# A change to a kernel

A Trainium2 kernel in raw Bass. Each change is traced through the code before it is run; then its result is given, and at the end why.

## The inputs

From the reference program:

~~~python
kernel_name = 'mk_perceiver_d2_seqx_r4_37ab73'
~~~

The reference program's inputs, by name, type and shape:

~~~text
x: float32 [16, 64, 256]
ctx_1024: float32 [16, 1024, 256]
mask_1x1xSxS2_bk0: bool [1, 1, 64, 1024]
L0_xattn_Wq: float32 [256, 256]
L0_xattn_bq: float32 [256]
L0_xattn_Wk: float32 [256, 256]
L0_xattn_bk: float32 [256]
L0_xattn_Wv: float32 [256, 256]
L0_xattn_bv: float32 [256]
L0_xattn_Wo: float32 [256, 256]
L0_xattn_bo: float32 [256]
L0_attn_Wq: float32 [1024, 256]
L0_attn_Wk: float32 [1024, 256]
L0_attn_Wv: float32 [1024, 256]
L0_attn_Wo: float32 [256, 1024]
L0_attn_q_gamma: float32 [64]
L0_attn_q_beta: float32 [64]
L0_attn_k_gamma: float32 [64]
L0_attn_k_beta: float32 [64]
L0_ffn_weights: float32 [256, 256]
L0_ffn_scale: float32 [256]
L0_ffn_bias: float32 [256]
L1_xattn_Wq: float32 [256, 256]
L1_xattn_bq: float32 [256]
L1_xattn_Wk: float32 [256, 256]
L1_xattn_bk: float32 [256]
L1_xattn_Wv: float32 [256, 256]
L1_xattn_bv: float32 [256]
L1_xattn_Wo: float32 [256, 256]
L1_xattn_bo: float32 [256]
L1_attn_ln1_g: float32 [256]
L1_attn_ln1_b: float32 [256]
L1_attn_ln2_g: float32 [256]
L1_attn_ln2_b: float32 [256]
L1_attn_rms_in_w: float32 [256]
L1_attn_Wq: float32 [256, 256]
L1_attn_Wk: float32 [256, 256]
L1_attn_Wv: float32 [256, 512]
L1_attn_conv_q_w: float32 [256, 4]
L1_attn_conv_k_w: float32 [256, 4]
L1_attn_conv_v_w: float32 [512, 4]
L1_attn_Wa: float32 [256, 4]
L1_attn_dt_bias: float32 [4]
L1_attn_A_log: float32 [4]
L1_attn_Wb: float32 [256, 4]
L1_attn_Wg: float32 [256, 512]
L1_attn_o_norm_w: float32 [128]
L1_attn_Wo: float32 [512, 256]
L1_attn_W2: float32 [256, 256]
L1_attn_b2: float32 [256]
L1_ffn_W1: float32 [8, 256, 1024]
L1_ffn_b1: float32 [8, 1024]
L1_ffn_W2: float32 [8, 1024, 256]
L1_ffn_b2: float32 [8, 256]
L1_ffn_Wr: float32 [256, 8]
L1_ffn_br: float32 [8]
~~~

## The kernel

This version passes the check below. Parts that the changes do not touch are left out, as marked.

~~~python
import concourse.bass as bass
from concourse import mybir
from contextlib import ExitStack, contextmanager
import numpy as np
F32 = mybir.dt.float32
BF16 = mybir.dt.bfloat16
U8 = mybir.dt.uint8
U32 = mybir.dt.uint32
ALU = mybir.AluOpType
ACT = mybir.ActivationFunctionType
AXX = mybir.AxisListType.X
P = 128
B, S, D = 16, 64, 256
# ... lines 14 to 35 left out
WX = D + 4
X_GATE, X_ROW, X_RS, X_NMR = D, D + 1, D + 2, D + 3
# ... lines 38 to 105 left out
def xt_scalar(act, s, banks, xt, scale=None, bias=None):
    for g in range(2):
        for k in range(KC):
            act.wait_ge(s.tp, 4 * (2 * g + k + 1))
            kw = {} if scale is None else dict(scale=scale[:, k:k + 1], bias=bias[:, k:k + 1])
            act.activation(xt[:, k, g * 512:(g + 1) * 512], banks[2 * g + k][:, :],
                           ACT.Copy if scale is None else ACT.Identity, **kw).then_inc(s.xt, 1)
def stage_abc(nc, c):
    with stage_semaphores(nc) as ctx:
# ... lines 115 to 143 left out
        last = sb("last", [P, 1])
# ... lines 145 to 219 left out
        W = sems("d_", "zero cleared loads fill out")
# ... lines 221 to 276 left out
        def _(pool):
# ... lines 278 to 296 left out
            with pool.Fori(0, steps_) as i:
                at = start_of(pool, i // B)
                pool.wait_ge(L["wfree"], i + 1)
                pool.nop(nofuse=True)
# ... lines 301 to 335 left out
        def exps(act, j, p, out_sem):
            for k in range(KC):
                i = act.activation(pr[:, p, j, k, :], s_bank[j][:, k * KW:(k + 1) * KW], ACT.Exp,
                                   bias=nms[:, p, j, k:k + 1], accum_out=rsum[:, p, 2 * j + k:2 * j + k + 1])
            i.then_inc(out_sem, 1)
        def keys_out(act, p, out_sem):
            for k in range(KC):
                i = act.activation(ks[:, p, k, :], k_bank[:, k * KW:(k + 1) * KW], ACT.Identity, bias=c.col("a_bk", k))
# ... lines 344 to 347 left out
        def _(act):
# ... lines 349 to 351 left out
            def rstd(N_, var, lv, rs, n):
                act.wait_ge(N_["mv"], n)
                act.activation(lv, var, ACT.Ln, bias=eps[:, 0:1]).then_inc(N_["lnv"], 1)
            def rstd2(N_, lv, rs, n):
                act.wait_ge(N_["lnv"], n)
                act.activation(rs, lv, ACT.Exp, scale=-0.5).then_inc(N_["rs"], 1)
# ... lines 358 to 367 left out
            with act.Fori(0, count_of(act)) as i:
                act.wait_ge(L["k"], i + 1)
                act.nop(nofuse=True)
                keys_out(act, 0, L["kev"])
                act.wait_ge(L["v"], i + 1)
                act.nop(nofuse=True)
                values_out(act, 0, L["vev"])
                for j in range(4):
                    act.wait_ge(L["nm"], 4 * i + (j + 1))
                    act.nop(nofuse=True)
# ... lines 378 to 406 left out
            def roots(g, ready, mid, done, t):
                act.wait_ge(ready, t + 1)
                act.activation(lss[:, g, :], ss[:, g, :], ACT.Ln, scale=1.0 / DA, bias=eps[:, 0:1]).then_inc(mid, 1)
                act.wait_ge(mid, t + 1)
                act.activation(rss[:, g, :], lss[:, g, :], ACT.Exp, scale=-0.5).then_inc(done, 1)
            def turned(dst, banks, ready, done, gname, bname, t):
                act.wait_ge(ready, t + 1)
                for i in range(2):
                    a = act.activation(dst[:, 4 * i:4 * i + 4, :].rearrange("p a n -> p (a n)"), banks[i][:, :],
                                       ACT.Identity, scale=c.col(gname, 0), bias=c.col(bname, 0))
                a.then_inc(done, 1)
            def fill_out(i):
                act.wait_ge(W["fill"], i + 1)
                src = q_banks[i % 2][:, :]
                if i < 4:
                    act.activation(c.dk[:, i // 2, (i % 2) * 512:(i % 2 + 1) * 512], src, ACT.Identity,
                                   bias=c.col("d_bk", i // 2)).then_inc(W["out"], 1)
# ... lines 424 to 480 left out
        def _(dve):
# ... lines 482 to 562 left out
            with dve.Fori(0, count_of(dve)) as i:
                b, u = i % B, i // B
                dve.wait_ge(L["nmkept"], i + 1)
                dve.nop(nofuse=True)
                for j in range(4):
                    dve.wait_ge(Lsc[j], i + 1)
                    dve.nop(nofuse=True)
# ... lines 570 to 579 left out
                for g in range(3):
                    dve.wait_ge(L["tp"], 3 * i + (g + 1))
                    dve.nop(nofuse=True)
# ... lines 583 to 589 left out
                dve.nop(nofuse=True)
# ... lines 591 to 598 left out
            dve.nop(nofuse=True)
# ... lines 600 to 683 left out
            for t in range(NT + 1):
# ... lines 685 to 703 left out
                if 0 < t <= NT:
                    xs = c.x[:, t - 1, :]
                    dve.wait_ge(U["oproj"], t)
                    dve.tensor_tensor(xs, xs, k_banks[0][:, 0:D], ALU.add).then_inc(U["xout"], 1)
# ... lines 708 to 726 left out
        def _(pe):
# ... lines 728 to 813 left out
            with pe.Fori(0, count_of(pe)) as i:
                pe.wait_ge(L["ct"], 16 * i + 16)
                pe.nop(nofuse=True)
# ... lines 817 to 823 left out
                pe.nop(nofuse=True)
# ... lines 825 to 827 left out
                pe.nop(nofuse=True)
                scores(lambda j, k: qw[32 * j:32 * j + 32, k, :], 0, Lsc)
                for g in range(3):
# ... lines 831 to 833 left out
                    pe.nop(nofuse=True)
# ... lines 835 to 839 left out
                pe.nop(nofuse=True)
# ... lines 841 to 880 left out
            for b in range(1, B):
# ... lines 882 to 916 left out
                if b == 1:
                    pe.wait_ge(L["folded"], steps_ + 1)
                    pe.nop(nofuse=True)
# ... lines 920 to 1080 left out
def stage_d(nc, c):
    with stage_semaphores(nc) as ctx:
# ... lines 1083 to 1157 left out
        def _(act):
# ... lines 1159 to 1161 left out
            def queries_out(t):
                act.wait_ge(z["qproj"], t + 1)
                for k in range(KC):
                    for e in range(2):
                        a = act.activation(qbd[:, t % 2, k, :, e * S:(e + 1) * S],
                                           m_bank[:, 256 + k * P:256 + (k + 1) * P].rearrange("p (b s) -> p b s", s=S),
                                           ACT.Identity, scale=sc4[:, e:e + 1], bias=bq4[:, k, e:e + 1])
# ... lines 1169 to 1179 left out
            def root(n, t):
                act.wait_ge(z["cmv"], n)
                act.activation(lc[:, n - 1:n], w.mv[:, t, 1:2], ACT.Ln, bias=eps[:, 0:1]).then_inc(z["clv"], 1)
                act.wait_ge(z["clv"], n)
                act.activation(w.rs[:, t:t + 1], lc[:, n - 1:n], ACT.Exp, scale=-0.5).then_inc(z["crs"], 1)
# ... lines 1185 to 1192 left out
            for t in range(NT + 3):
# ... lines 1194 to 1207 left out
                if 1 < t < NT + 2:
                    u = t - 2
                    act.wait_ge(z["mv"], u + 1)
                    act.activation(lv[:, u % 2, 0:1], w.mv[:, u, 1:2], ACT.Ln, bias=eps[:, 0:1])
                    act.activation(lv[:, u % 2, 1:2], w.mv[:, u, 1:2], ACT.Ln, scale=1.0 + 1e-5, bias=eps[:, 1:2]
# ... lines 1213 to 1216 left out
                    act.activation(rs[:, u % 2, :], lv[:, u % 2, :], ACT.Exp, scale=-0.5).then_inc(z["rs"], 1)
# ... lines 1218 to 1222 left out
                if 0 < t <= NT:
# ... lines 1224 to 1228 left out
                    for k in range(KC):
                        a = act.activation(ot[:, u % 2, k, :].rearrange("p (b s) -> p b s", s=S), o2[:, :, k * S:(k + 1) * S],
                                           ACT.Identity, bias=c.col("d_bv", k))
                    a.then_inc(z["ot"], 1)
                if 1 < t < NT + 2:
# ... lines 1234 to 1237 left out
                    act.activation(lms[:, u % 2:u % 2 + 1], ms[:, u % 2:u % 2 + 1], ACT.Ln, scale=1.0 / D, bias=eps[:, 2:3]
                                   ).then_inc(z["lms"], 1)
                    act.wait_ge(z["lms"], u + 1)
                    act.activation(rms[:, u % 2:u % 2 + 1], lms[:, u % 2:u % 2 + 1], ACT.Exp, scale=-0.5).then_inc(z["rms"], 1)
        @block.vector
        def _(dve):
# ... lines 1244 to 1278 left out
            for t in range(NT + 3):
# ... lines 1280 to 1297 left out
                if 1 < t < NT + 2:
                    u = t - 2
                    xs = c.x[:, u, :]
                    dve.wait_ge(z["xbo"], u + 1)
                    dve.wait_ge(z["oproj"], u + 1)
                    dve.tensor_tensor(xs, xs, xp_bank[:, 256:512], ALU.add).then_inc(z["xout"], 1)
                    dve.wait_ge(z["xout"], u + 1)
                    dve.bn_stats(w.st[:, u, :], xs).then_inc(z["stats"], 1)
# ... lines 1306 to 1308 left out
                    dve.scalar_tensor_tensor(h0[:, u % 2, :], xs, w.mv[:, u, 0:1], c.row("e_g1"), ALU.subtract, ALU.mult
# ... lines 1310 to 1454 left out
def stage_e(nc, c):
    with stage_semaphores(nc) as ctx:
# ... lines 1457 to 1506 left out
        z = sems("eps proj tap part conv qkv gproj gate gw ab u eb ea re nabs ex den rden zz z2 po lp sp g dec sq ss ssq lrow lrt lsum lss graw rss irk bk rq2 "
                 "irep lc dabc kk kq scan lT aT lm bdz abd y yout zx x xt0 xt xbd vt bv dl de o osq oss oss2 osd orr ors on "
                 "og ogt ogs enc x1 xs st mv ve sd rs xn xtp xtd f2 b2 gel xout w2b cw w2g fst fmv fve flv frs ftp fxt flg lgs nmr ids ew")
# ... lines 1510 to 1534 left out
        def _(pool):
# ... lines 1536 to 1603 left out
            for i, t in enumerate(VT):
                pool.wait_ge(z["x1"], i + 1)
                pool.tensor_tensor(c.x[:, t, :], c.x[:, t, :], x1[:, t, :], ALU.add).then_inc(z["xs"], 1)
        @block.scalar
        def _(act):
# ... lines 1609 to 1611 left out
            act.activation(eb[:, :, :], ab[:, :, 4:8], ACT.Exp, scale=-1.0).then_inc(z["eb"], 1)
# ... lines 1613 to 1615 left out
            def tap(i):
# ... lines 1617 to 1621 left out
                act.activation(cv[:, i % 3, :, :].rearrange("p b s -> p (b s)"), ps[:, at:at + 1024], ACT.Copy,
                               scale=c.col("e_cw", 4 * m + 3)).then_inc(z["tap"], 1)
# ... lines 1624 to 1634 left out
            def inverse_lengths(g, src):
                act.activation(lss[:, g, :, :].rearrange("p t (c n) -> p t c n", c=2), src, ACT.Ln, scale=1.0 if g else 64.0, bias=eps[:, 1 - g:2 - g]).then_inc(z["lss"], 1)
                act.wait_ge(z["lss"], 2 - g)
                act.activation(rss[:, g, :, :], lss[:, g, :, :], ACT.Exp, scale=-1.0 if g else -0.5).then_inc(z["rss"], 1)
# ... lines 1639 to 1667 left out
            act.activation(dec[:, :, :], sp[:, :, :], ACT.Exp, scale=-1.0).then_inc(z["dec"], 1)
            act.activation(irk[:, :, :], lss[:, 1, :, :], ACT.Exp, scale=0.5).then_inc(z["irk"], 1)
# ... lines 1670 to 1717 left out
            def o_root(g):
                act.wait_ge(z["oss2"], g + 1)
                act.activation(osd[:, of_half(g)], oss[:, of_half(g)], ACT.Sqrt, scale=1.0 / VD, bias=eps[:, 0:1]
# ... lines 1721 to 1771 left out
            act.activation(xb[:, :, X_RS:X_RS + 1].rearrange("p t n -> p (t n)"), w.sd[:, :], ACT.Exp, scale=-0.5).then_inc(z["frs"], 1)
        @block.vector
        def _(dve):
# ... lines 1775 to 1913 left out
            def x_out(i):
                t = VT[i]
                dve.wait_ge(z["gel"], i + 1)
                dve.wait_ge(z["xs"], i + 1)
# ... lines 1918 to 1956 left out
            rs = xb[:, :, X_RS:X_RS + 1]
            dve.scalar_tensor_tensor(xb[:, :, X_NMR:X_NMR + 1].rearrange("p t n -> p (t n)"), w.mv[:, :, 0], -1.0,
# ... lines 1959 to 1963 left out
        def _(pe):
# ... lines 1965 to 2061 left out
            with pe.Fori(1, LEVELS - 1) as lv:
                pe.wait_ge(z["lm"], lv + 1)
                for g in range(4):
                    pe.wait_ge(z["x"], 4 * lv + g - 3)
                    pe.nop(nofuse=True)
                    product(Y[g], lm, x_, g).then_inc(z["y"], 1)
                for g in range(4):
                    pe.wait_ge(z["yout"], 4 * lv + g - 3)
                    pe.wait_ge(z["xt"], 4 * lv + g - 3)
                    pe.nop(nofuse=True)
# ... lines 2072 to 2170 left out
def stage_f(nc, c, out):
    with stage_semaphores(nc) as ctx:
# ... lines 2173 to 2175 left out
        slots = c.slots
# ... lines 2177 to 2184 left out
        wr, before, ones, tab, ids = c.f_small
        iota = tab[:, 0:E]
        over = tab[:, E:E + E * NT].rearrange("p (e k) -> p e k", e=E)
        again = tab[:, E + E * NT:E + 2 * E * NT]
        place = tab[:, E + 2 * E * NT:].rearrange("p (s n) -> p s n", s=2)
        lb, sh, ex, cand, hot = (sb(n, [P, NT, E]) for n in "lb sh ex cand hot".split())
        posm, posh = (sb(n, [P, E, NT]) for n in "posm posh".split())
        mx, se, ix = (sb(n, [P, NT]) for n in "mx se ix".split())
        run = sb("run", [P, E * NT])
        cmp_ = sb("cmp", [P, E, NT])
        cnt = sb("cnt", [P, E])
        first = sb("first", [P, E + 1])
        pos = sb("pos", [P, NT])
        posi = sb("posi", [P, NT], U32)
        pick = sb("pick", [P, 2, NT, P])
        ends = sb("ends", [1, E], mybir.dt.int32)
        xs = sb("xs", [P, 4, WX])
        xsn = sb("xsn", [P, D])
        row = sb("row", [P, 1], U32)
        xts = sb("xts", [P, 2, KC, P])
        hb = sb("hb", [P, FC, P])
        yb = sb("yb", [P, D])
        hy = sb("hy", [P, D])
        z = sems("lb mx sh ex se rse cand ix hot tot rank run cmp cnt zero first posa posb posh pos posi pick xn picked ends scattered "
                 "xs0 xs nrm row rows_out xst xts hid act ypr yb2 yb stored")
        s_w = [sem(f"w{e}") for e in range(E)]
        block = ctx.enter_context(nc.Block())
        of_tile = lambda i: xs[:, bass.ds(i % 4, 1), :].rearrange("p b n -> p (b n)")
        def tiles(eng, body):
            eng.wait_ge(z["ends"], 1)
            at = 0
            for e in range(E):
                end = eng.value_load(ends[0:1, e:e + 1], min_val=e + 1, max_val=MAXT)
                with eng.Fori(at, end) as i:
                    body(e, i)
                at = end
            return at
        @block.sync
        def _(sp):
            sp.wait_ge(z["scattered"], 16 * NT)
            sp.dma_start(xs[:, 0:2, :], slots[0:2 * P, :].rearrange("(b p) d -> p b d", p=P)).then_inc(z["xs0"], 16)
            sp.dma_start(xs[:, 2, :], slots[2 * P:3 * P, :]).then_inc(z["xs"], 16)
            sp.wait_ge(z["xs"], 16)
            for e in range(3, E):
                if e > 4:
                    sp.wait_ge(s_w[e - 2], 32)
                sp.dma_start(w1[e], c.d["f_w1"][e, :, :].rearrange("(k p) n -> p k n", p=P)).then_inc(s_w[e], 16)
                sp.dma_start(w2[e], c.d["f_w2"][e, :, :].rearrange("(k p) n -> p k n", p=P)).then_inc(s_w[e], 16)
        @block.gpsimd
        def _(pool):
            pool.sem_inc(z["row"], 1)
            pool.dma_start(b2[:, :], c.d["f_b2"].partition_broadcast(P)).then_inc(z["stored"], 16)
            pool.wait_ge(z["rse"], 1)
            pool.wait_ge(z["posi"], 1)
            for t in range(NT):
                pool.indirect_dma_start(slots, bass.IndirectOffsetOnAxis(ap=posi[:, t:t + 1], axis=0),
                                        xb[:, t, :], None).then_inc(z["scattered"], 16)
            pool.wait_ge(z["xs0"], 16)
            def write(e, i):
                pool.wait_ge(z["nrm"], i + 1)
                pool.nop(nofuse=True)
                pool.wait_ge(z["stored"], i * 16 + 16)
                pool.nop(nofuse=True)
                pool.sem_inc(z["rows_out"], 1)
                pool.tensor_copy(row[:, :], of_tile(i)[:, X_ROW:X_ROW + 1].bitcast(U32)).then_inc(z["row"], 1)
                pool.wait_ge(z["row"], i + 2)
                pool.wait_ge(z["yb"], i + 2)
                pool.nop(nofuse=True)
                pool.indirect_dma_start(out, bass.IndirectOffsetOnAxis(ap=row[:, 0:1], axis=0), yb[:, :], None,
                                        bounds_check=N - 1, oob_is_err=False).then_inc(z["stored"], 16)
            end = tiles(pool, write)
            pool.wait_ge(z["stored"], end * 16 + 16)
            pool.nop(nofuse=True)
        @block.scalar
        def _(act):
            def normed(t0, t1):
                for t in range(t0, t1):
                    act.activation(xn[:, t, :], xb[:, t, 0:D], ACT.Identity, scale=xb[:, t, X_RS:X_RS + 1],
                                   bias=xb[:, t, X_NMR:X_NMR + 1]).then_inc(z["xn"], 1)
            normed(0, 2)
            act.wait_ge(z["sh"], 1)
            act.activation(ex[:, :, :], sh[:, :, :], ACT.Exp).then_inc(z["ex"], 1)
            normed(2, NT)
            act.preload_act_table_set("gelu_and_others")
# ... lines 2269 to 2280 stand in the diff
                act.dma_start(of_tile(i + 3), slots[bass.ds(i * P + 3 * P, P), :]).then_inc(z["xs"], 16)
            def hidden(e, i):
                for m in range(FC):
                    act.wait_ge(z["hid"], i * FC + (m + 1))
                    act.activation(hb[:, m, :], bank[m % 4][:, 0:P], ACT.Gelu, bias=c.col("f_b1", e * FC + m)
                                   ).then_inc(z["act"], 1)
                next_rows(i)
            end = tiles(act, hidden)
            act.wait_ge(z["xs"], end * 16 + 16)
            act.nop(nofuse=True)
        @block.vector
        def _(dve):
            dve.tensor_tensor(lb[:, :, :], lg[:, :, :], c.row("f_br").unsqueeze(1).to_broadcast([P, NT, E]), ALU.add
                              ).then_inc(z["lb"], 1)
            dve.memset(first[:, 0:1], 0.0).then_inc(z["zero"], 1)
            dve.wait_ge(z["lb"], 1)
            dve.reduce_max(mx[:, :], lb[:, :, :], AXX).then_inc(z["mx"], 1)
            dve.wait_ge(z["mx"], 1)
            dve.tensor_tensor(sh[:, :, :], lb[:, :, :], mx[:, :].unsqueeze(2).to_broadcast([P, NT, E]), ALU.subtract
                              ).then_inc(z["sh"], 1)
            dve.wait_ge(z["sh"], 1)
            dve.scalar_tensor_tensor(cand[:, :, :], sh[:, :, :], 0.0, iota.unsqueeze(1).to_broadcast([P, NT, E]),
                                     ALU.is_ge, ALU.mult).then_inc(z["cand"], 1)
            dve.wait_ge(z["cand"], 1)
            dve.tensor_reduce(ix[:, :], cand[:, :, :], AXX, ALU.min).then_inc(z["ix"], 1)
            dve.wait_ge(z["ix"], 1)
            dve.tensor_tensor(hot[:, :, :], cand[:, :, :], ix[:, :].unsqueeze(2).to_broadcast([P, NT, E]),
                              ALU.is_equal).then_inc(z["hot"], 1)
            dve.wait_ge(z["ex"], 1)
            dve.reduce_sum(se[:, :], ex[:, :, :], AXX).then_inc(z["se"], 1)
            dve.wait_ge(z["se"], 1)
            dve.reciprocal(xb[:, :, X_GATE:X_GATE + 1].rearrange("p t n -> p (t n)"), se[:, :]).then_inc(z["rse"], 1)
            dve.wait_ge(z["tot"], 1)
            dve.tensor_tensor_scan(run[:, :], again, bank[7][:, 0:E * NT], 0.0, ALU.mult, ALU.add).then_inc(z["run"], 1)
            dve.wait_ge(z["run"], 1)
            by_expert = run[:, :].rearrange("p (e t) -> p e t", e=E)
            dve.tensor_tensor(cmp_[:, :, :], by_expert[:, :, NT - 1:NT].to_broadcast([P, E, NT]), over,
                              ALU.is_gt).then_inc(z["cmp"], 1)
            dve.wait_ge(z["rank"], 1)
            dve.tensor_tensor(posm[:, :, :], by_expert, bank[5][:, 0:E * NT].rearrange("p (e t) -> p e t", e=E),
                              ALU.add).then_inc(z["posa"], 1)
            dve.wait_ge(z["cmp"], 1)
            dve.reduce_sum(cnt[:, :], cmp_[:, :, :], AXX).then_inc(z["cnt"], 1)
            dve.wait_ge(z["cnt"], 1)
            dve.wait_ge(z["zero"], 1)
            dve.tensor_tensor_scan(first[:, 1:E + 1], ones[:, 0:E], cnt[:, :], 0.0, ALU.mult, ALU.add).then_inc(z["first"], 1)
            dve.wait_ge(z["first"], 1)
            dve.wait_ge(z["posa"], 1)
            dve.scalar_tensor_tensor(posm[:, :, :], first[:, 0:E].unsqueeze(2).to_broadcast([P, E, NT]), float(P),
                                     posm[:, :, :], ALU.mult, ALU.add).then_inc(z["posb"], 1)
            dve.wait_ge(z["posb"], 1)
            dve.tensor_tensor(posh[:, :, :], posm[:, :, :], hot[:, :, :].rearrange("p t e -> p e t"), ALU.mult).then_inc(z["posh"], 1)
            dve.wait_ge(z["posh"], 1)
            dve.reduce_sum(pos[:, :], posh[:, :, :].rearrange("p e t -> p t e"), AXX).then_inc(z["pos"], 1)
            dve.wait_ge(z["pos"], 1)
            dve.tensor_copy(posi[:, :], pos[:, :]).then_inc(z["posi"], 1)
            for s in range(2):
                for g in range(2):
                    half = slice(4 * g, 4 * g + 4)
                    dve.tensor_tensor(pick[:, s, half, :], place[:, s:s + 1, :].to_broadcast([P, 4, P]),
                                      pos[:, half].unsqueeze(2).to_broadcast([P, 4, P]), ALU.is_equal).then_inc(z["pick"], 1)
            dve.tensor_copy(ends[:, :], first[0:1, 1:E + 1]).then_inc(z["ends"], 1)
            for k in range(KC):
                dve.wait_ge(z["picked"], 1)
                m = dve.tensor_copy(xts[:, 0, k, :], bank[4 + 2 * k][:, 0:P])
            m.then_inc(z["xts"], 1)
            dve.wait_ge(z["picked"], 2)
            dve.tensor_copy(xsn[:, :], bank[7][:, 0:D]).then_inc(z["nrm"], 1)
            dve.sem_inc(z["yb"], 1)
            dve.sem_inc(z["yb2"], 1)
            dve.wait_ge(z["stored"], 16)
            def out_(e, i):
                dve.wait_ge(z["xst"], i + 2)
                dve.tensor_scalar(xts[:, bass.ds((i + 1) % 2, 1), :, :].rearrange("p b k n -> p (b k n)"), bank[4][:, 0:D],
                                  1.0, None, ALU.mult).then_inc(z["xts"], 1)
                dve.wait_ge(z["ypr"], i + 1)
                dve.wait_ge(z["yb"], i + 1)
                dve.tensor_tensor(hy[:, :], bank[5][:, 0:D], b2[:, e * D:(e + 1) * D], ALU.add).then_inc(z["yb2"], 1)
                dve.wait_ge(z["yb2"], i + 2)
                dve.wait_ge(z["rows_out"], i + 1)
                dve.nop(nofuse=True)
# ... lines 2362 to 2367 stand in the diff
            warm(pe, c, bank[0][:, 0:P], 14)
            pe.wait_ge(z["hot"], 1)
            by_expert = hot[:, :, :].rearrange("p t e -> p e t")
            pe.matmul(bank[7][:, 0:E * NT].rearrange("p (e t) -> p e t", e=E), ones[:, :], by_expert, start=True, stop=True
                      ).then_inc(z["tot"], 1)
            pe.matmul(bank[5][:, 0:E * NT].rearrange("p (e t) -> p e t", e=E), before[:, :], by_expert, start=True, stop=True
                      ).then_inc(z["rank"], 1)
            warm(pe, c, bank[0][:, 0:P], 22)
            for g in range(2):
                pe.wait_ge(z["pick"], g + 1)
                pe.wait_ge(z["xn"], 4 * g + 4)
                for t in range(4 * g, 4 * g + 4):
                    for k in range(KC):
                        m = pe.matmul(bank[4 + 2 * k][:, 0:P], xn[:, t, k * P:(k + 1) * P], pick[:, 0, t, :], start=(t == 0),
                                      stop=(t == NT - 1))
            m.then_inc(z["picked"], 1)
            for t in range(NT):
                if t % 4 == 0:
                    pe.wait_ge(z["pick"], 3 + t // 4)
                m = pe.matmul(bank[7][:, 0:D], pick[:, 1, t, :], xn[:, t, :], start=(t == 0), stop=(t == NT - 1))
            m.then_inc(z["picked"], 1)
            def turn():
                for k in range(KC):
                    m = pe.transpose(bank[4][:, k * P:(k + 1) * P], xsn[:, k * P:(k + 1) * P], c.ident[:, :])
                m.then_inc(z["xst"], 1)
            def tile(e, i):
                pe.wait_ge(z["xts"], i + 1)
                for m in range(FC):
                    pe.wait_ge(z["act"], i * FC + (m + 1))
                    for kk in range(KC):
                        j = pe.matmul(bank[m % 4][:, 0:P], w1[e][:, kk, m * P:(m + 1) * P],
                                      xts[:, bass.ds(i % 2, 1), kk, :].rearrange("p b n -> p (b n)"),
                                      start=(kk == 0), stop=(kk == KC - 1))
                    j.then_inc(z["hid"], 1)
                pe.wait_ge(z["yb2"], i + 1)
                for m in range(FC):
                    if m == 4:
                        pe.wait_ge(z["nrm"], i + 1)
                        turn()
                    pe.wait_ge(z["act"], i * FC + (m + 5))
                    j = pe.matmul(bank[5][:, 0:D], hb[:, m, :], w2[e][:, m, :], start=(m == 0), stop=(m == FC - 1))
                j.then_inc(z["ypr"], 1)
            def body(e, i):
                if e > 2:
                    pe.wait_ge(s_w[e], 32)
                tile(e, i)
            tiles(pe, body)
def build(nc, d, out):
    ctx = ExitStack()
    with ctx:
        c = Names()
        c.d = d
        c.slots = nc.dram_tensor("slots", ((MAXT + 3) * P, WX), F32, kind="Internal").ap()
        def sb(name, shape, dt=F32):
            return ctx.enter_context(nc.sbuf_tensor(name, shape, dt))
        c.xb = sb("x", [P, NT, WX])
        c.x = c.xb[:, :, 0:D]
        c.xn = sb("xnorm", [P, NT, D])
        c.ident = sb("ident", [P, P])
        c.identb = sb("identb", [P, P], BF16)
        c.eo = sb("evenodd", [P, 2])
        c.cols = sb("cols", [P, NCOLS])
        c.rows = sb("rows", [P, NROWS])
        c.w = Names()
        c.w.st = sb("ln_st", [P, NT, 6])
        c.w.mv = sb("ln_mv", [P, NT, 2])
        c.w.ve = sb("ln_ve", [P, NT])
        c.w.sd = sb("ln_sd", [P, NT])
        c.w.rs = sb("ln_rs", [P, NT])
        c.col = lambda n, i: c.cols[:, COLS[n][0] + i:COLS[n][0] + i + 1]
        c.row = lambda n, i=0, m=None: c.rows[:, ROWS[n][0] + i:ROWS[n][0] + i + (m or ROWS[n][1])]
        c.f_small = [ctx.enter_context(nc.sbuf_tensor(f"f_{n}", shape, dt)) for n, shape, dt in (
            ("wr", [P, KC, E], F32), ("before", [P, P], F32), ("ones", [P, P], F32), ("tab", [P, NTAB_F], F32),
            ("ids", [P, NT], U32))]
        c.lg = sb("logits", [P, NT, E])
        with ExitStack() as held_d:
            def sb_d(name, shape, dt=F32):
                return held_d.enter_context(nc.sbuf_tensor(name, shape, dt))
            c.dk = sb_d("d_k", [P, KC, N])
            c.dv = sb_d("d_v", [P, NT, 2, D])
# ... lines 2448 to 2543 left out
~~~

## The check

Each version is built for the chip and then run in the instruction-level simulator with its race detector on. The run must end, and the outputs must be finite and agree with the reference within bounds. A version can fail by a data race, a semaphore race, a deadlock, NaN or inf, wrong values, a read of memory that it has not written, or a refusal by the build. The simulator fills memory that was never written with NaN and refuses most reads of bytes that still belong to an earlier tile.

## Change 1, to the kernel above

~~~diff
--- before.py
+++ after.py
@@ -2269,12 +2269,6 @@
             act.sem_inc(z["act"], 4)
             act.sem_inc(z["xst"], 1)
             def next_rows(i):
-                act.wait_ge(z["xs"], i * 16 + 16)
-                act.wait_ge(z["xst"], i + 2)
-                act.nop(nofuse=True)
-                a = of_tile(i + 2)
-                act.activation(xsn[:, :], a[:, 0:D], ACT.Identity, scale=a[:, X_RS:X_RS + 1], bias=a[:, X_NMR:X_NMR + 1]
-                               ).then_inc(z["nrm"], 1)
                 act.wait_ge(z["yb"], i + 1)
                 act.wait_ge(z["row"], i + 1)
                 act.nop(nofuse=True)
@@ -2362,6 +2356,11 @@
                 kept = of_tile(i)
                 dve.scalar_tensor_tensor(yb[:, :], hy[:, :], kept[:, X_GATE:X_GATE + 1], kept[:, 0:D], ALU.mult, ALU.add
                                          ).then_inc(z["yb"], 1)
+                dve.wait_ge(z["xs"], i * 16 + 16)
+                dve.nop(nofuse=True)
+                a = of_tile(i + 2)
+                dve.tensor_scalar(xsn[:, :], a[:, 0:D], a[:, X_RS:X_RS + 1], a[:, X_NMR:X_NMR + 1], ALU.mult, ALU.add
+                                  ).then_inc(z["nrm"], 1)
             tiles(dve, out_)
         @block.tensor
         def _(pe):
~~~

### Trace

1. Hunks.
- Hunk 1, ACT `next_rows(i)`: removes `act.wait_ge(z["xs"], i * 16 + 16)`, the wait on `xst` for i + 2, a nop, and the activation that writes `xsn` from `of_tile(i + 2)` and increments `nrm`. The waits on `yb` and `row` and the load of `of_tile(i + 3)` stay.
- Hunk 2, DVE `out_(e, i)`: after the `yb` increment it adds a wait on `xs` for 16i + 16, a nop, and a `tensor_scalar` that writes `xsn` and increments `nrm`.

2. Is the new operand legal? It has one SBUF tensor `a[:, 0:D]`, two fp32 [P, 1] scalars (`X_RS`, `X_NMR`), and an fp32 output of [128, 256]. The Trainium skill (VectorE) allows two pointer scalars when they share a dtype. scale*x + bias becomes x*rs + nmr, the same formula with possible rounding differences. Columns 258 and 259 arrive with the WX = 260 wide row. The value is sound.

3. Does `xsn` get overwritten while PE reads it? `turn()` in tile i reads it and raises `xst`. `act.sem_inc(z["xst"], 1)` makes that value i + 2. `out_(i)` begins with `dve.wait_ge(z["xst"], i + 2)`, before the new write. For i = 0 it waits for 2, for i = 5 for 7. The removed ACT wait is replaced on DVE.

4. Does moving `nrm` make a cycle? It starts at 1 from the `bank[7]` copy. PE tile 0 needs 1 and turns. `out_(0)` gets `xst` 2 and `ypr` 1, then gives `nrm` 2, which PE tile 1 needs at m == 4. In general tile i needs i + 1, given by `out_(i-1)`, which needs only tile i-1. Pool `write(i)` needs `nrm` i + 1, then raises `rows_out`, which `out_(i)` needs. The last `out_(end-1)` needs `xs` at 16*end, and `next_rows(end-2)` issues that load without waiting on it. No cycle follows.

5. Is slot reuse still held? The load of `of_tile(i + 3)` goes into slot (i-1)%4. The kept read of tile i-1 is over when `yb` reaches i + 1, and Pool's row read when `row` does. The new read of tile i-1 as `a` was in `out_(i-3)`, earlier on the same DVE queue and followed through `nrm` by PE work. For i = 1, slot 0 is released by `yb` 2 and `row` 2. The SBUF slots close.

6. What did the removed `xs` wait order on ACT? In the old code the SP load of tile 2 gave 16, and ACT saw 16 before issuing tile 3, then 32 before tile 4. One load at a time incremented `xs`. In the new code `next_rows(0)` waits for `yb` at 1, met by `dve.sem_inc(z["yb"], 1)`, and `row` at 1, met by `pool.sem_inc(z["row"], 1)`. Neither speaks of `xs`.

7. Does a longer path order it? `hidden(0)` waits for `hid`, from PE tile 0's first half. That needs `xts` 1, from `picked` and the DVE copies. The PE wait on `nrm` comes after those `hid` increments, and e = 0 has no `s_w` wait. Nothing there comes from SP, `xs0` or `xs`. The tile 3 load can therefore be issued while SP's tile 2 load is in flight.

8. At i = 1, ACT needs `yb` 2, raised in `out_(0)` before its new wait for `xs` 16. Tile 4's load can also start before `xs` has been seen at 16. In a middle trip, i = 5, `yb` 6 comes in `out_(4)` before its wait for 80; only `out_(3)`'s 64 is behind it. Loads of tiles 6 and 7 may still be open when tile 8 is issued.

9. The Trainium skill (DMA) states that the engines finish independently, and that two in-flight DMAs sharing a semaphore can fill a count before the first has landed. `sp.wait_ge(z["xs"], 16)` and DVE's wait for 16 can therefore be met by increments of tiles 2 and 3 together. The DVE read of `a` is then uncovered as well.

10. Does another ordering go with that wait? SP issues its loads after `scattered` reaches 16*NT. ACT inherited this through `xs` 16. Now its read of `slots[3P:4P]` has no path from the scatters, so a DRAM race is possible too. Final waits on `xs` still count 16*end + 16 correctly.

11. Weighing: values, `xsn` and the cycle question hold. The missing order on ACT breaks `xs`: waits at 16, 32 and later can be met by different loads, on every trip. The `slots` race has the same root and could be named first, but its indirect writes may be timed well clear, whereas the mixed increments recur at each wait. A semaphore race on `xs` is the forecast, with a data race as the near alternative.

Verdict before the run: it fails with a semaphore race (chance of passing: 8 in 100).

### Result

The version failed with a data race.

~~~text
RaceCondition: Single-core race (core 0)
READ(slots) without proper synchronization with prior op WRITE(slots) that updates f_scattered to 16, but this READ only waited on f_scattered >= 0 since its last clear or decrement (16 increments before that are not counted). Both are SDMA packets (numbered per (queue, engine) ring, over the whole run, in the order their producers registered them): prior is packet #2 on SWDGE queue 0 (qPoolDynamic) engine 0; current is packets on HWDGE queue of Activation (qActDynamicHW) engines 0,1,2,3,4,5,6,7,8,9,10,11,12,13,14,15 (#2 on engine 0): different DMA queues, and nothing but a waited semaphore or [cut]
Prior Instruction I-8024 :  PL DMACopy out=[dt.float32@slots_set:[[260, 2304], [1, 260]]] in=[dt.float32@x_set:[[2080, 128], [1, 260]], dt.uint32@f_posi_set:[[8, 128], [1, 1]], R[Pool_last_index_8022]] queue=qPoolDynamic mode=Copy oob_is_err=True cce_op=AluOpType.bypass single_packet=False ant_dge_precooked=False  update:S[f_scattered]+=16
Current Instruction I-8509 : ACT DMACopy out=[dt.float32@f_xs_set:R[Activation_tmp_8499][[1040, 128], [1, 260]], R64[Activation_bcreg0_lo:Activation_bcreg0_hi]] in=[dt.float32@slots_set:R[Activation_tmp_8507][[260, 128], [1, 260]], R64[Activation_bcreg0_lo:Activation_bcreg0_hi]] queue=qActDynamicHW mode=Copy oob_is_err=True cce_op=AluOpType.bypass single_packet=False ant_dge_precooked=True  update:S[f_xs]+=16
~~~

## Trying a fix

Steps 6, 7 and 10 found it: I-8509 is ACT's tile 3 load, reading slots with f_scattered known only >= 0; I-8024 is a Pool scatter. Restoring ACT's xs wait inherits SP's 16*NT wait and also orders the f_xs increments. The message is cut after "or".

~~~diff
--- before.py
+++ after.py
@@ -2270,4 +2270,6 @@
             act.sem_inc(z["xst"], 1)
             def next_rows(i):
+                act.wait_ge(z["xs"], i * 16 + 16)
+                act.nop(nofuse=True)
                 act.wait_ge(z["yb"], i + 1)
                 act.wait_ge(z["row"], i + 1)
~~~

ACT issues the load of tile i + 3 only after xs reaches 16i + 16, so every load follows the scatters and the preceding load, and DVE's equal wait counts increments that come first. The awaited load was issued one trip earlier, or by SP, so no cycle arises. The xst and nrm handoffs stay on DVE. Remaining risk is a fault in the moved tensor_scalar that the race hid, or its rounding; both look small. Chance of passing: 90 in 100.

The patched version passed the check.

The run confirms that the restored ACT wait removes the reported race without a deadlock or wrong values, in the simulator and not on a chip. It cures the fault and keeps the normalization on DVE. It gives up issuing a load before the preceding one has landed. A wait on `scattered` in ACT plus one semaphore per slot would be another mend. The added nop was not tested alone.

## Why change 1 failed

The rule that decides is in the Trainium skill (DMA): DMAs on different queues are not ordered with each other, and a waited completion semaphore gives that order. Before the change, ACT's wait for `xs` at 16 passed on the order that SP had taken from `sp.wait_ge(z["scattered"], 16 * NT)`. A chip could load rows not yet scattered; how often was not run.

The trace in hindsight. Step 10 reached the reported fault, and step 11 then ranked it second because the indirect writes "may be timed well clear". That assumed the checker needs overlap in time. The check goes by waited semaphores, and steps 6 and 7 had already shown that neither the waits on `yb` and `row` nor the one on `hid` gives a path.

The order of events also decided it. The first ACT load reads `slots` when it is issued in `next_rows(0)`, and only afterwards can it add anything to `xs`. The mixed increments of step 9 therefore come after the unordered read.

That second fault, loads of several tiles filling `xs` together, follows from the code, but no run reported it. The patched version does not have it: ACT sees 16i + 16 before issuing tile i + 3. The new increment is thus ordered after the increments that DVE's wait counts, which is enough even if DVE has not yet waited.

To carry over. When a wait is moved to another engine along with its consumer, check what later DMAs on the old engine inherited through it, including DRAM order. Where two faults share that root, place first the one whose access is issued before the other's increments exist.
